# Prologue rework: finer load semaphores, weight staging moved between stack buffers, and first-batch layernorm started before weight preparation

A Trainium2 kernel in raw Bass, reviewed for correctness before it was run.

## The reference

~~~python
import numpy as np
import jax
import jax.numpy as jnp
def _softmax(x, axis=-1):
    return jax.nn.softmax(x, axis=axis)
def _gelu(x):
    return jax.nn.gelu(x, approximate=True)
def _silu(x):
    return jax.nn.silu(x)
def _sigmoid(x):
    return jax.nn.sigmoid(x)
def _layernorm(x, axis=-1, eps=1e-05):
    m = jnp.mean(x, axis=axis, keepdims=True)
    v = jnp.var(x, axis=axis, keepdims=True)
    return (x - m) / jnp.sqrt(v + eps)
def _scatter_add(tgt, idx, src, axis=0):
    return tgt.at[idx].add(src)
def _segment_sum(src, seg, n):
    return jax.ops.segment_sum(src, seg, n)
kernel_name = 'mk_cond_seq_d1_seqx_r4_96e6b1'
def setup_inputs(seed: int=0):
    np.random.seed(seed)
    _w = jnp.asarray
    def _rec_inputs():
        import jax
        import jax.numpy as jnp
        _rk = jax.random.key(seed)
        x = 7.22e-05 + 1 * jax.random.normal(jax.random.fold_in(_rk, 1), (8, 512, 256), jnp.float32)
        _lenS = 512 - jax.random.randint(jax.random.fold_in(_rk, 7), (8,), 0, max(1, 512 // 4) + 1, jnp.int32)
        _lenS2 = 512 - jax.random.randint(jax.random.fold_in(_rk, 8), (8,), 0, max(1, 512 // 4) + 1, jnp.int32)
        cond_1024 = 0.00782532 + 1.00527 * jax.random.normal(jax.random.fold_in(_rk, 11), (8, 256), jnp.float32)
        return (x, cond_1024)
    x, cond_1024 = _rec_inputs()
    def _L0_cond_setup():
        import jax, jax.numpy as jnp
        import numpy as np
        H = 256
        NH = 16
        DH = H // NH
        MLP = 4 * H
        EPS = 1e-05
        def _ln(x):
            m = jnp.mean(x, axis=-1, keepdims=True)
            v = jnp.mean((x - m) ** 2, axis=-1, keepdims=True)
            return (x - m) * jax.lax.rsqrt(v + EPS)
        def _modulate(x, shift, scale):
            return x * (1.0 + scale[:, None, :]) + shift[:, None, :]
        key = jax.random.key(seed)
        ks = jax.random.split(key, 12)
        s = 1.0 / np.sqrt(H)
        inp = {'x': jax.random.normal(ks[0], (8, 256, H), jnp.float32), 'c': jax.random.normal(ks[1], (8, H), jnp.float32), 'Wc': jax.random.normal(ks[2], (H, 6 * H), jnp.float32) * s, 'bc': jnp.zeros((6 * H,), jnp.float32), 'Wq': jax.random.normal(ks[3], (H, H), jnp.float32) * s, 'bq': jnp.zeros((H,), jnp.float32), 'Wk': jax.random.normal(ks[4], (H, H), jnp.float32) * s, 'bk': jnp.zeros((H,), jnp.float32), 'Wv': jax.random.normal(ks[5], (H, H), jnp.float32) * s, 'bv': jnp.zeros((H,), jnp.float32), 'Wo': jax.random.normal(ks[6], (H, H), jnp.float32) * s, 'bo': jnp.zeros((H,), jnp.float32), 'W1': jax.random.normal(ks[7], (H, MLP), jnp.float32) * s, 'b1': jnp.zeros((MLP,), jnp.float32), 'W2': jax.random.normal(ks[8], (MLP, H), jnp.float32) * (1.0 / np.sqrt(MLP)), 'b2': jnp.zeros((H,), jnp.float32)}
        return inp
    _L0_cond_all = _L0_cond_setup()
    _L0_cond_in = {k: v for k, v in _L0_cond_all.items() if k in ('Wc', 'bc', 'Wq', 'bq', 'Wk', 'bk', 'Wv', 'bv', 'Wo', 'bo', 'W1', 'b1', 'W2', 'b2')}
    del _L0_cond_all
    return {'x': x, 'cond_1024': cond_1024, 'L0_cond_Wc': _L0_cond_in['Wc'], 'L0_cond_bc': _L0_cond_in['bc'], 'L0_cond_Wq': _L0_cond_in['Wq'], 'L0_cond_bq': _L0_cond_in['bq'], 'L0_cond_Wk': _L0_cond_in['Wk'], 'L0_cond_bk': _L0_cond_in['bk'], 'L0_cond_Wv': _L0_cond_in['Wv'], 'L0_cond_bv': _L0_cond_in['bv'], 'L0_cond_Wo': _L0_cond_in['Wo'], 'L0_cond_bo': _L0_cond_in['bo'], 'L0_cond_W1': _L0_cond_in['W1'], 'L0_cond_b1': _L0_cond_in['b1'], 'L0_cond_W2': _L0_cond_in['W2'], 'L0_cond_b2': _L0_cond_in['b2']}
def reference(x, cond_1024, L0_cond_Wc, L0_cond_bc, L0_cond_Wq, L0_cond_bq, L0_cond_Wk, L0_cond_bk, L0_cond_Wv, L0_cond_bv, L0_cond_Wo, L0_cond_bo, L0_cond_W1, L0_cond_b1, L0_cond_W2, L0_cond_b2):
    import jax
    import jax.numpy as jnp
    def _L0_cond_ref(x, c, Wc, bc, Wq, bq, Wk, bk, Wv, bv, Wo, bo, W1, b1, W2, b2):
        import jax, jax.numpy as jnp
        import numpy as np
        H = 256
        NH = 16
        DH = H // NH
        MLP = 4 * H
        EPS = 1e-05
        def _ln(x):
            m = jnp.mean(x, axis=-1, keepdims=True)
            v = jnp.mean((x - m) ** 2, axis=-1, keepdims=True)
            return (x - m) * jax.lax.rsqrt(v + EPS)
        def _modulate(x, shift, scale):
            return x * (1.0 + scale[:, None, :]) + shift[:, None, :]
        B, S, _ = x.shape
        c6 = jax.nn.silu(c) @ Wc + bc
        sh_msa, sc_msa, g_msa, sh_mlp, sc_mlp, g_mlp = jnp.split(c6, 6, axis=-1)
        xm = _modulate(_ln(x), sh_msa, sc_msa)
        q = (xm @ Wq + bq).reshape(B, S, NH, DH)
        k = (xm @ Wk + bk).reshape(B, S, NH, DH)
        v = (xm @ Wv + bv).reshape(B, S, NH, DH)
        q = q / DH
        w = jnp.einsum('bqhc,bkhc->bhqk', q, k)
        w = jax.nn.softmax(w, axis=-1)
        y = jnp.einsum('bhqk,bkhc->bqhc', w, v).reshape(B, S, H)
        x = x + g_msa[:, None, :] * (y @ Wo + bo)
        xm2 = _modulate(_ln(x), sh_mlp, sc_mlp)
        h = jax.nn.gelu(xm2 @ W1 + b1, approximate=False)
        x = x + g_mlp[:, None, :] * (h @ W2 + b2)
        return x
    x = _L0_cond_ref(x, cond_1024, L0_cond_Wc, L0_cond_bc, L0_cond_Wq, L0_cond_bq, L0_cond_Wk, L0_cond_bk, L0_cond_Wv, L0_cond_bv, L0_cond_Wo, L0_cond_bo, L0_cond_W1, L0_cond_b1, L0_cond_W2, L0_cond_b2)
    return x
_drawn_inputs = setup_inputs
def setup_inputs(seed=0):
    import zlib
    import numpy as np
    out = dict(_drawn_inputs(seed))
    spreads = {'L0_cond_bc': (0.0, 0.1),
     'L0_cond_bq': (0.0, 2.0),
     'L0_cond_bk': (0.0, 2.0),
     'L0_cond_bv': (0.0, 0.1),
     'L0_cond_bo': (0.0, 0.1),
     'L0_cond_b1': (0.0, 0.1),
     'L0_cond_b2': (0.0, 0.1)}
    factors = {}
    for name, (base, spread) in spreads.items():
        noise = np.random.default_rng([zlib.crc32(name.encode()), seed]).standard_normal(out[name].shape)
        drawn = base * np.exp(spread * noise) if base else spread * noise
        out[name] = jnp.asarray(drawn.astype(out[name].dtype))
    for name, factor in factors.items():
        out[name] = (out[name] * factor).astype(out[name].dtype)
    return out
~~~

## The kernel before

This version passed the check below.

Parts that the change does not touch are left out, as marked.

~~~python
from contextlib import ExitStack
import concourse.bass as bass
from concourse import mybir
F32 = mybir.dt.float32
F32R = mybir.dt.float32r
BF16 = mybir.dt.bfloat16
ALU = mybir.AluOpType
ACT = mybir.ActivationFunctionType
AXX = mybir.AxisListType.X
NB, S, H = 8, 512, 256
NH, DH = 16, 16
MLP = 4 * H
P = 128
KC = H // P
TT = S // P
JT = MLP // P
QPARTS = (0, 0, 1, 1, 0, 2)
KPARTS = (0, 1, 0, 1, 2, 0)
NSLOT = len(QPARTS)
MROW = NSLOT * DH
KROWS = MROW + 2
G = 4
NG = NH // G
STEPS = NG * TT
EPS = 1e-5
QK_BANKS = (4, 5, 2, 3)
C_BLOCKS = (1, 1) + (3,) * (STEPS - 2)
TURN_BLOCKS, QK_BLOCKS, V_BLOCKS = (1, 1), (0, 1, 0, 1), (0, 1, 0, 1)
UP_BLOCKS, DOWN_BLOCKS = (1, 1, 1), (2, 2, 2, 2, 2, 1, 0, 0)
assert sum(map(sum, (C_BLOCKS, TURN_BLOCKS, QK_BLOCKS, V_BLOCKS, UP_BLOCKS, DOWN_BLOCKS))) == NH * TT
HB, HR = 2, 3
SH1, SC1, G1, SH2, SC2, G2 = range(6)
def dit_block(nc, x, c, Wc, bc, Wq, bq, Wk, bk, Wv, bv, Wo, bo, W1, b1, W2, b2, out,
              c6_scr, parts_scr, y_scr, r_scr):
    with ExitStack() as ctx:
        def sb(name, shape, dt=F32):
            return ctx.enter_context(nc.sbuf_tensor(name, shape, dt))
        def sem(name):
            return ctx.enter_context(nc.semaphore(name))
        ps = ctx.enter_context(nc.psum_tensor("ps", [P, 8, 512], F32))
# ... lines 41 to 60 left out
        z = [z1, z1]
        zh = [sb(f"zh{n}", [P, KC, S], F32R) for n in (1, 2)]
        zl = [sb(f"zl{n}", [P, KC, S], F32R) for n in (1, 2)]
        qst = [sb(f"qst{n}", [P, NH, S], BF16) for n in (0, 1)]
        kst = [sb(f"kst{n}", [P, NH, S], BF16) for n in (0, 1)]
        stage = qst[1][:].rearrange("p h s -> p (h s)").bitcast(F32).rearrange("p (n f) -> p n f", n=2)
        vaug = [sb(f"vaug{n}", [P, TT, NH, 2 * DH]) for n in (0, 1)]
        mx = sb("mx", [P, TT, NH])
        mrow = sb("mrow", [NH, 2, S], BF16)
        prob = sb("prob", [P, 2, G, S])
        prob_flat = prob[:].rearrange("p n g s -> p (n g s)")
        parts = prob_flat[:, 0:6 * S].bitcast(BF16).rearrange("p (j n s) -> p j n s", j=4, n=3)
        rest = prob_flat[:, 6 * S:8 * S].rearrange("p (n s) -> p n s", n=2)
        yc = sb("yc", [P, KC, S])
# ... lines 75 to 82 left out
        xd = sb("xd", [P, TT, H])
        x1 = sb("x1", [P, TT, H])
        hb = z1
        hh = sb("hh", [P, HR, S], F32R)
        hl = sb("hl", [P, HR, S], F32R)
        osb = xn[1]
        w_loaded, w_split, c6_loaded = sem("w_loaded"), sem("w_split"), sem("c6_loaded")
        c6_written, warm_set = sem("c6_written"), sem("warm_set")
        const_set, ident_set, prep_dve, prep_pe, prep_act = (
            sem("const_set"), sem("ident_set"), sem("prep_dve"), sem("prep_pe"), sem("prep_act"))
        xa_loaded = sem("xa_loaded")
        xd_loaded = sem("xd_loaded")
        ga_loaded = sem("ga_loaded")
# ... lines 96 to 98 left out
        xn_done = [sem(f"xn_done{n}") for n in (1, 2)]
        tp_done = [sem(f"tp_done{n}") for n in (1, 2)]
        z_done = [sem(f"z_done{n}") for n in (1, 2)]
        zh_done = [sem(f"zh_done{n}") for n in (1, 2)]
# ... lines 103 to 152 left out
        def runs(i, lag):
            return not isinstance(i, int) or 0 <= i + lag < NB
        def later(i, lag, n):
            return not isinstance(i, int) or i + lag >= n
        def early(i):
            return isinstance(i, int) and i < 0
        block = ctx.enter_context(nc.Block())
        @block.sync
        def _(sp):
            sp.dma_start(stage[0:NB, 1, 0:H], c).then_inc(c6_loaded, 16)
            sp.dma_start(stage[0:NB, 1, 256:256 + 6 * H], bc.rearrange("(o f) -> o f", o=1).broadcast_to([NB, 6 * H]))\
                .then_inc(c6_loaded, 16)
            wc_sb = vaug[0][:].rearrange("p t h d -> p (t h d)")
            sp.dma_start(wc_sb[:, 0:1536], Wc[0:P, :]).then_inc(c6_loaded, 16)
            sp.dma_start(qst[0][:].rearrange("p h s -> p (h s)").bitcast(F32)[:, 0:1536], Wc[P:H, :]).then_inc(c6_loaded, 16)
            for n, w in enumerate((Wq, Wk, Wv, Wo)):
                sp.dma_start(stage[:, 0, n * 512:(n + 1) * 512].rearrange("p (c f) -> p c f", c=KC),
                             w.rearrange("(c p) f -> p c f", p=P)).then_inc(w_loaded, 16)
            sp.dma_start(kst[0][:].rearrange("p h s -> p (h s)").bitcast(F32)[:, 0:2048].rearrange("p (c f) -> p c f", c=KC),
                         W1.rearrange("(c p) f -> p c f", p=P)).then_inc(w_loaded, 16)
            sp.dma_start(kst[0][:].rearrange("p h s -> p (h s)").bitcast(F32)[:, 2048:4096].rearrange("p (c f) -> p c f", c=JT),
                         W2.rearrange("(c p) f -> p c f", p=P)).then_inc(w_loaded, 16)
            at = 0
            for b, rows in ((bq, KC), (bk, KC), (bv, KC), (b1, JT)):
                sp.dma_start(stage[at:at + rows, 1, 1792:1920], b.rearrange("(c p) -> c p", p=P)).then_inc(w_loaded, 16)
                at += rows
            for d, b in ((bo_b, bo), (b2_b, b2)):
                sp.dma_start(d[:], b.rearrange("(o f) -> o f", o=1).broadcast_to([P, H])).then_inc(w_loaded, 16)
            sp.wait_ge(prep_dve, 4)
            sp.dma_start(c6_scr[:], stage[0:NB, 1, 256:256 + 6 * H]).then_inc(c6_written, 16)
            sp.wait_ge(c6_written, 16)
            def step(i, par):
                if runs(i, 2):
                    b = i + 2
                    if later(i, 2, 1):
                        sp.wait_ge(tp_done[0], b)
                    sp.dma_start(xa[:], x[bass.ds(b, 1)].rearrange("o (t p) f -> p (o t) f", p=P)).then_inc(xa_loaded, 16)
                if runs(i, 0):
                    if later(i, 0, 1):
                        sp.wait_ge(x1_done, i)
                    sp.dma_start(xd[:], x[bass.ds(i, 1)].rearrange("o (t p) f -> p (o t) f", p=P)).then_inc(xd_loaded, 16)
                    sp.dma_start(ga[:], c6_scr[bass.ds(i, 1), G1 * H:(G1 + 1) * H].broadcast_to([P, H])).then_inc(ga_loaded, 16)
                if runs(i, -1):
                    if later(i, -1, 1):
                        sp.wait_ge(o_gated, i - 1)
                    sp.dma_start(gm[:], c6_scr[bass.ds(i - 1, 1), G2 * H:(G2 + 1) * H].broadcast_to([P, H])).then_inc(gm_loaded, 16)
                if runs(i, 0):
                    for g in range(NG):
                        sp.wait_ge(y_evac, NG * i + g + 1)
                        sp.dma_start(y_scr[G * g:G * (g + 1)].rearrange("h r s -> (h r) s"), ysb[:, g % 2, :]).then_inc(y_written[g % 2], 16)
                    for n in range(2):
                        sp.wait_ge(y_written[n], 32 * i + 32)
                    sp.dma_start(den, y_scr[:, DH, :].rearrange("h (a s) -> h a s", s=NH * S // P)).then_inc(yc_loaded, 16)
                    sp.wait_ge(xg_done, i + 1)
                    for k in range(KC):
                        sp.dma_start(yc[:, k, :], y_scr[8 * k:8 * k + 8, 0:DH, :]).then_inc(yc_loaded, 16)
                def write_parts(b, j):
                    sp.wait_ge(part_l, 4 * b + j + 1)
# ... lines 211 to 213 left out
                def load_stack(b, w):
                    sp.wait_ge(parts_written[w], 32 * b + 32)
                    for slot in range(NSLOT):
                        stk, which = (qst, QPARTS) if w == 0 else (kst, KPARTS)
                        sp.dma_start(stk[par][slot * DH:(slot + 1) * DH, :, :],
                                     parts_scr[w, which[slot]].rearrange("(h d) s -> d h s", d=DH)).then_inc(stack_loaded, 16)
                if runs(i, 2):
                    write_parts(i + 2, 0)
                    write_parts(i + 2, 1)
                    if early(i):
                        load_stack(i + 2, 0)
                if runs(i, 0):
                    sp.wait_ge(rec_done, i + 1)
# ... lines 227 to 230 left out
                if runs(i, 0):
                    sp.wait_ge(r_written, 16 * i + 16)
                    for k in range(KC):
                        sp.dma_start(rb[:, k, :], r_scr[8 * k:8 * k + 8].unsqueeze(1).broadcast_to([8, DH, S])).then_inc(rb_loaded, 16)
                if runs(i, 2):
                    if not early(i):
# ... lines 237 to 247 left out
            schedule(step, sp)
            sp.wait_ge(out_written, 16 * NB)
        @block.gpsimd
        def _(pool):
            pool.memset(ident[:], 0.0).then_inc(ident_set, 1)
            pool.wait_ge(ident_set, 1)
            pool.affine_select(out=ident[:], in_=ident[:], compare_op=ALU.not_equal, fill=1.0, base=0,
                               pattern=[[-1, P]], channel_multiplier=1).then_inc(ident_set, 1)
            pool.memset(warm[:], 0.0).then_inc(warm_set, 1)
            pool.memset(mhalf[:], -0.5).then_inc(const_set, 1)
            pool.wait_ge(const_set, 1)
            pool.memset(kst[1][MROW:KROWS, :, :], -1.0).then_inc(const_set, 1)
            pool.wait_ge(const_set, 2)
            pool.memset(vaug[1][:, :, :, DH:], 1.0).then_inc(const_set, 1)
            pool.wait_ge(w_split, 1)
            pool.tensor_tensor(wqkvo[1][:].rearrange("p n c f -> p (n c f)"), stage[:, 0, :],
                               wqkvo[0][:].rearrange("p n c f -> p (n c f)").bitcast(F32), ALU.subtract).then_inc(const_set, 1)
            kf = kst[0][:].rearrange("p h s -> p (h s)").bitcast(F32)
            pool.wait_ge(w_split, 3)
            pool.tensor_tensor(w1[1][:].rearrange("p c f -> p (c f)"), kf[:, 0:2048],
                               w1[0][:].rearrange("p c f -> p (c f)").bitcast(F32), ALU.subtract).then_inc(const_set, 1)
            pool.tensor_tensor(w2[1][:].rearrange("p c f -> p (c f)"), kf[:, 2048:4096],
                               w2[0][:].rearrange("p c f -> p (c f)").bitcast(F32), ALU.subtract).then_inc(const_set, 1)
            pool.wait_ge(const_set, 6)
            pool.memset(kst[0][MROW:KROWS, :, :], -1.0).then_inc(const_set, 1)
            pool.wait_ge(const_set, 7)
            pool.wait_ge(prep_pe, 2)
            pool.memset(vaug[0][:, :, :, DH:], 1.0).then_inc(const_set, 1)
            def norm(n, b):
                pool.wait_ge(stat_done[n], 3 * b + 3)
                pool.tensor_tensor(rstd[n][:], vare[n][:], mhalf[:], ALU.pow).then_inc(rstd_done[n], 1)
            def z_lo(n, b):
                pool.wait_ge(zh_done[n], 2 * b + 2)
                pool.tensor_tensor(zl[n][:], z[n][:], zh[n][:].bitcast(F32), ALU.subtract).then_inc(zl_done[n], 1)
            def step(i, par):
                if runs(i, -1):
                    norm(1, i - 1)
                if runs(i, 2):
                    norm(0, i + 2)
                if runs(i, -1):
                    pool.wait_ge(gm_loaded, 16 * i)
                    pool.wait_ge(yh_done, i)
                    pool.wait_ge(yl_done, i)
                    pool.tensor_tensor(gbias, gm[:], b2_b[:], ALU.mult).then_inc(gb2_done, 1)
                    pool.wait_ge(gb2_done, i)
                    pool.wait_ge(xn_done[1], i)
                    pool.tensor_tensor(x1[:], x1[:], gbias.unsqueeze(1).broadcast_to([P, TT, H]), ALU.add).then_inc(x1g_done, 1)
                if runs(i, 0):
                    pool.wait_ge(ga_loaded, 16 * i + 16)
                    if later(i, 0, 1):
                        pool.wait_ge(x1g_done, i)
                    pool.tensor_tensor(gbias, ga[:], bo_b[:], ALU.mult).then_inc(gbo_done, 1)
                    pool.wait_ge(gbo_done, i + 1)
                    pool.wait_ge(xd_loaded, 16 * i + 16)
                    pool.tensor_tensor(xd[:], xd[:], gbias.unsqueeze(1).broadcast_to([P, TT, H]), ALU.add).then_inc(xg_done, 1)
                if runs(i, 2):
                    b = i + 2
                    for j in range(4):
                        if j == 1 and runs(i, -1):
                            z_lo(1, i - 1)
                        pool.wait_ge(part_m, 4 * b + j + 1)
                        pool.tensor_tensor(parts[:, j, 2, :], rest[:, j % 2, :], parts[:, j, 1, :], ALU.subtract).then_inc(part_l, 1)
                elif runs(i, -1):
                    z_lo(1, i - 1)
                if runs(i, -1):
                    b = i - 1
                    for j in range(JT):
                        pool.wait_ge(hh_done, JT * b + j + 1)
                        pool.tensor_tensor(hl[:, j % HR, :], hb[:, j % HB, :], hh[:, j % HR, :].bitcast(F32), ALU.subtract).then_inc(hl_done, 1)
            schedule(step, pool)
        @block.scalar
        def _(act):
            act.wait_ge(warm_set, 1)
            act.wait_ge(prep_pe, 1)
            act.activation(z[0][:, 0, 0:KC * NB], ps[:, 0, 0:KC * NB], ACT.Exp, scale=-1.0).then_inc(prep_act, 1)
            def load_table(func):
                act.activation(warm[:, 1:2], warm[:, 0:1], func)
            def modulate(n, b, banks, shift, scale):
                act.wait_ge(tp_done[n], b + 1)
                if n == 1 and later(b, 3, 3) and (not isinstance(b, int) or b + 3 < NB):
                    act.wait_ge(zl_done[0], b + 4)
                if n == 0 and later(b, -4, 0):
                    act.wait_ge(hl_done, JT * (b - 3))
                if n == 1 and later(b, -1, 0):
                    act.wait_ge(hl_done, JT * b)
                if n == 0 and later(b, 0, 1):
                    act.wait_ge(zl_done[0], b)
                for k in range(KC):
                    act.activation(z[n][:, k, :], ps[:, banks + k, :], ACT.Identity, bias=mod[:, 2 * shift + k, bass.ds(b, 1)],
                                   scale=mod[:, 2 * scale + k, bass.ds(b, 1)]).then_inc(z_done[n], 1)
            def evacuate_y(b, g):
                act.wait_ge(pv_done, STEPS * b + TT * g + TT)
                if g >= 2:
                    act.wait_ge(y_written[g % 2], 32 * b + 16)
                elif later(b, 0, 1):
                    act.wait_ge(yn_done, b)
                act.activation(ysb[:, g % 2, :], ps[:, 4 + g % 2, :], ACT.Copy).then_inc(y_evac, 1)
            def step(i, par):
                if runs(i, 0):
                    for w in range(2):
                        act.wait_ge(parts_written[w], 32 * (i + 2) if runs(i, 1) else 32 * NB)
                    for s in range(STEPS):
                        for p in range(2):
                            act.wait_ge(st_done, 32 * i + 2 * s + p + 1)
                            if s >= 2:
                                act.wait_ge(pv_done, STEPS * i + s - 1)
                            elif later(i, 0, 1):
                                act.wait_ge(pv_done, STEPS * i)
                            act.activation(prob[:, s % 2, 2 * p:2 * p + 2, :], ps[:, 2 * p:2 * p + 2, :], ACT.Exp,
                                           scale=1.0 / DH).then_inc(exp_done, 1)
                        if s >= 5 and s % TT == 1:
                            evacuate_y(i, s // TT - 1)
                if runs(i, 2):
                    modulate(0, i + 2, 2, SH1, SC1)
                if runs(i, 0):
                    evacuate_y(i, NG - 1)
                if runs(i, -1):
                    modulate(1, i - 1, 0, SH2, SC2)
                if runs(i, 2):
                    b = i + 2
                    for j in range(4):
                        act.wait_ge(qk_done, 4 * b + j + 1)
                        if j % 2 == 0 and later(i, 2, 1) and not runs(i, 0):
                            act.wait_ge(parts_written[j // 2], 32 * b)
                        act.activation(parts[:, j, 0, :], ps[:, QK_BANKS[j], :], ACT.Identity,
                                       bias=bqk[:, j // 2, j % 2:j % 2 + 1]).then_inc(part_h, 1)
                    for n in range(2):
                        act.wait_ge(v_done, 2 * b + n + 1)
                        act.activation(vaug[par][:, 2 * n:2 * n + 2, :, 0:DH],
                                       ps[:, 4 + n, :].rearrange("p (t h d) -> p t h d", t=2, d=DH), ACT.Copy).then_inc(vaug_done, 1)
                if runs(i, -1):
                    b = i - 1
                    load_table(ACT.Gelu)
                    for j in range(JT):
                        act.wait_ge(w1_done, JT * b + j + 1)
                        if j >= HB:
                            act.wait_ge(hl_done, JT * b + j - HB + 1)
                        else:
                            act.wait_ge(zl_done[1], i)
                        act.activation(hb[:, j % HB, :], ps[:, 4 + j % 2, :], ACT.Gelu, bias=b1_t[:, j:j + 1]).then_inc(gelu_done, 1)
                    if runs(i, 1):
                        load_table(ACT.Exp)
            schedule(step, act)
        @block.tensor
        def _(pe):
            def three(out_, ah, al, bh, bl, start, stop=True):
                for n, (a, b) in enumerate(((ah, bh), (ah, bl), (al, bh))):
                    m = pe.matmul(out_, a, b, start=start and n == 0, stop=stop and n == 2, skip_group_check=True)
                return m
            pe.wait_ge(ident_set, 2)
            pe.wait_ge(c6_loaded, 64)
            for k in range(KC):
                m = pe.transpose(ps[:, 0, k * NB:(k + 1) * NB], stage[0:NB, 1, k * P:(k + 1) * P], ident[0:NB, 0:NB])
            m.then_inc(prep_pe, 1)
            pe.wait_ge(prep_dve, 3)
            wc = [vaug[0][:].rearrange("p t h d -> p (t h d)"), qst[0][:].rearrange("p h s -> p (h s)").bitcast(F32)]
            for n in range(3):
                for k in range(KC):
                    m = pe.matmul(ps[0:NB, 1 + n, :], z[0][:, 1, k * NB:(k + 1) * NB], wc[k][:, n * 512:(n + 1) * 512],
                                  start=k == 0, stop=k == KC - 1)
            m.then_inc(prep_pe, 1)
            pe.wait_ge(prep_dve, 4)
            for n in range(12):
                m = pe.transpose(ps[:, 4, n * NB:(n + 1) * NB], stage[0:NB, 1, 256 + n * P:256 + (n + 1) * P], ident[0:NB, 0:NB])
            pe.wait_ge(w_loaded, 12 * 16)
            nb = 3 * KC + JT
            m = pe.transpose(ps[:, 4, 96:96 + nb], stage[0:nb, 1, 1792:1920], ident[0:nb, 0:nb])
            m.then_inc(prep_pe, 1)
            pe.wait_ge(prep_dve, 7)
            pe.wait_ge(const_set, 8)
            def transposes(n, b, bank):
                pe.wait_ge(xn_done[n], b + 1)
                for k in range(KC):
                    for t in range(TT):
                        m = pe.transpose(ps[:, bank + k, t * P:(t + 1) * P], xn[n][:, t, k * P:(k + 1) * P], ident[:])
                m.then_inc(tp_done[n], 1)
            block_at = [0]
            def scores(i, par, blocks, banks=(6, 7)):
# ... lines 426 to 443 left out
            def pv(b, par, s):
                g, kt = s // TT, s % TT
                pe.wait_ge(exp_done, 32 * b + 2 * s + 2)
                if kt == 0:
                    if g >= 2:
                        pe.wait_ge(y_evac, NG * b + g - 1)
                    elif later(b, 0, 1):
                        pe.wait_ge(x1_gated, b)
                for q in range(G):
                    m = pe.matmul(ps[32 * q:32 * q + 32, 4 + g % 2, :], vaug[par][:, kt, G * g + q, :], prob[:, s % 2, q, :],
                                  start=kt == 0, stop=kt == TT - 1, skip_group_check=True)
                m.then_inc(pv_done, 1)
            def step(i, par):
                has_b, has_c, has_a, has_mlp = runs(i, 1), runs(i, 0), runs(i, 2), runs(i, -1)
                others = (lambda n: 0) if early(i) else (lambda n: n)
                if has_c:
                    pe.wait_ge(m_loaded, 32 * (i + 1))
                    pe.wait_ge(vaug_done, 2 * (i + 2) if has_b else 2 * NB)
                    pe.wait_ge(part_l, 4 * (i + 2) if has_b else 4 * NB)
                    if later(i, 0, 2):
                        pe.wait_ge(o_gated, i - 1)
                    for s in range(STEPS):
                        g, kt = s // TT, s % TT
                        for p in range(2):
                            if s:
                                pe.wait_ge(exp_done, 32 * i + 2 * s - 1 + p)
                            for q in (2 * p, 2 * p + 1):
                                m = pe.matmul(ps[:, q, :], kst[par][0:KROWS, G * g + q, kt * P:(kt + 1) * P],
                                              qst[par][0:KROWS, G * g + q, :], start=True, stop=True)
                            m.then_inc(st_done, 1)
# ... lines 474 to 484 left out
                scores(i, par, others(TURN_BLOCKS[0]))
                if has_mlp:
                    transposes(1, i - 1, 0)
                scores(i, par, others(TURN_BLOCKS[1]))
                if has_a:
                    b = i + 2
                    for w in range(2):
                        for m in range(2):
                            if w == 0 and has_c:
                                pe.wait_ge(y_evac, NG * (i + 1) + m - 1)
                            for k in range(KC):
                                if w == 0 and m == 0:
                                    pe.wait_ge(zh_done[0], 2 * b + k + 1)
                                for n in range(2):
                                    pe.matmul(ps[:, QK_BANKS[2 * w + m], :], wqkvo[n][:, w, k, m * P:(m + 1) * P], zh[0][:, k, :],
                                              start=k == 0 and n == 0, stop=False)
                        pe.wait_ge(zl_done[0], b + 1)
                        for m in range(2):
# ... lines 503 to 519 left out
                if has_mlp:
                    b = i - 1
                    def up(j):
                        if j >= 2:
                            pe.wait_ge(gelu_done, JT * b + j - 1)
                        elif j == 0:
                            pe.wait_ge(zh_done[1], 2 * i)
# ... lines 527 to 529 left out
                            else:
                                pe.wait_ge(y_evac, NG * (i + 1) if has_c else NG * NB)
                        for k in range(KC):
                            f = slice(j * P, (j + 1) * P)
# ... lines 534 to 536 left out
                    def down(j):
                        pe.wait_ge(hl_done, JT * b + j + 1)
                        if j == 0:
                            pe.wait_ge(rest_done, 4 * (i + 3) if has_a else 4 * NB)
                        for t in range(TT):
                            f = slice(t * P, (t + 1) * P)
# ... lines 543 to 561 left out
                if has_c:
                    pe.wait_ge(yh_done, i + 1)
                    pe.wait_ge(yl_done, i + 1)
                    if has_mlp:
                        pe.wait_ge(gelu_done, JT * i)
                    elif has_a:
                        pe.wait_ge(vaug_done, 2 * (i + 3))
# ... lines 569 to 577 left out
        def _(dve):
            dve.wait_ge(prep_act, 1)
            e = z[0][:, 0, 0:KC * NB]
            dve.tensor_scalar(e, e, 1.0, None, ALU.add).then_inc(prep_dve, 1)
            dve.wait_ge(prep_dve, 1)
            dve.reciprocal(z[0][:, 0, 64:64 + KC * NB], e).then_inc(prep_dve, 1)
            dve.wait_ge(prep_dve, 2)
            dve.tensor_tensor(z[0][:, 1, 0:KC * NB], ps[:, 0, 0:KC * NB], z[0][:, 0, 64:64 + KC * NB], ALU.mult).then_inc(prep_dve, 1)
            dve.wait_ge(prep_pe, 2)
            c6 = stage[0:NB, 1, 256:256 + 6 * H]
            dve.tensor_tensor(c6, ps[0:NB, 1:4, :].rearrange("p n f -> p (n f)"), c6, ALU.add).then_inc(prep_dve, 1)
            dve.wait_ge(w_loaded, 12 * 16)
            dve.tensor_copy(wqkvo[0][:].rearrange("p n c f -> p (n c f)"), stage[:, 0, :]).then_inc(w_split, 1)
            kf = kst[0][:].rearrange("p h s -> p (h s)").bitcast(F32)
            dve.tensor_copy(w1[0][:].rearrange("p c f -> p (c f)"), kf[:, 0:2048]).then_inc(w_split, 1)
            dve.tensor_copy(w2[0][:].rearrange("p c f -> p (c f)"), kf[:, 2048:4096]).then_inc(w_split, 1)
            dve.wait_ge(prep_pe, 3)
            dve.tensor_copy(mod[:].rearrange("p n b -> p (n b)"), ps[:, 4, 0:12 * NB]).then_inc(prep_dve, 1)
            dve.wait_ge(prep_dve, 5)
            for n in (SC1, SC2):
                m = dve.tensor_scalar(mod[:, 2 * n:2 * n + 2, :], mod[:, 2 * n:2 * n + 2, :], 1.0, None, ALU.add)
            m.then_inc(prep_dve, 1)
            dve.tensor_copy(bias_t[:], ps[:, 4, 96:96 + 3 * KC + JT]).then_inc(prep_dve, 1)
            dve.wait_ge(prep_dve, 7)
            def statistics(n, b, src, t):
                if t == 0:
                    if later(b, 0, 1):
                        dve.wait_ge(xn_done[n], b)
                    if n == 1:
                        dve.wait_ge(x1_done, b + 1)
                    else:
                        dve.wait_ge(xa_loaded, 16 * (b + 1))
                m = dve.bn_stats(stats[n][:, t, :], src[:, t, :])
                if t == TT - 1:
                    m.then_inc(stat_done[n], 1)
            def variance(n, b):
                dve.wait_ge(stat_done[n], 3 * b + 1)
                dve.memset(vare[n][:], EPS)
# ... lines 616 to 618 left out
                dve.wait_ge(stat_done[n], 3 * b + 2)
                dve.tensor_tensor(vare[n][:], mv[n][:, :, 1], vare[n][:], ALU.add).then_inc(stat_done[n], 1)
            def normalise(n, b, src, t):
                if t == 0:
                    dve.wait_ge(rstd_done[n], b + 1)
# ... lines 624 to 626 left out
                m = dve.tensor_scalar(xn[n][:, t, :], src[:, t, :], mv[n][:, t, 0:1], rstd[n][:, t:t + 1],
                                      ALU.subtract, ALU.mult)
                if t == TT - 1:
                    m.then_inc(xn_done[n], 1)
            def norm_piece(n, b, src, k):
                if k < TT:
                    statistics(n, b, src, k)
                elif k == TT:
                    variance(n, b)
                elif k > TT:
                    normalise(n, b, src, k - TT - 1)
            block_at = [0]
            def row_max(i, blocks, banks=(6, 7)):
                if not runs(i, 1):
                    return
                for _ in range(blocks):
                    n = block_at[0]
                    block_at[0] = (n + 1) % (NH * TT)
                    if n == 0 and later(i, 1, 1):
                        dve.wait_ge(mt_done, i + 1)
                    dve.wait_ge(s_done, 64 * (i + 1) + n + 1)
# ... lines 648 to 653 left out
            def step(i, par):
                has_b, has_c, has_a, has_mlp = runs(i, 1), runs(i, 0), runs(i, 2), runs(i, -1)
                others = (lambda n: 0) if early(i) else (lambda n: n)
                def maxima_rows():
# ... lines 658 to 663 left out
                    dve.wait_ge(mrow_done, 2 * (i + 1) + 1)
                    dve.tensor_tensor(mrow[:, 1, :], ps[0:NH, 6, :], mrow[:, 0, :], ALU.subtract).then_inc(mrow_done, 1)
                ln2 = {2: (0, 1), 3: (2, 3), 4: (4,), 7: (5, 6), 8: (7, 8)}
                ln1 = {5: (0, 1), 6: (2, 3), 9: (4,), 12: (5, 6), 13: (7, 8)}
                for s in range(STEPS):
                    for n in range(3):
                        if has_c:
                            row_max(i, min(1, max(0, C_BLOCKS[s] - n)))
                        if n < 2:
                            if has_mlp:
                                for k in ln2.get(s, ())[n:n + 1]:
                                    norm_piece(1, i - 1, x1, k)
                            if has_a:
                                for k in ln1.get(s, ())[n:n + 1]:
                                    norm_piece(0, i + 2, xa, k)
                row_max(i, others(TURN_BLOCKS[0]))
                if has_a:
                    z_hi(0, i + 2)
                    dve.wait_ge(zh_done[0], 2 * (i + 3))
                    dve.tensor_tensor(zl[0][:], z[0][:], zh[0][:].bitcast(F32), ALU.subtract).then_inc(zl_done[0], 1)
                row_max(i, others(TURN_BLOCKS[1]))
                if has_mlp:
                    z_hi(1, i - 1)
                def rest_of(b, j):
# ... lines 688 to 690 left out
                    dve.scalar_tensor_tensor(out=rest[:, j % 2, :], in0=ps[:, QK_BANKS[j], :], scalar=bqk[:, j // 2, j % 2:j % 2 + 1],
                                             in1=parts[:, j, 0, :], op0=ALU.add, op1=ALU.subtract).then_inc(rest_done, 1)
                    dve.wait_ge(rest_done, 4 * b + j + 1)
                    dve.tensor_copy(parts[:, j, 1, :], rest[:, j % 2, :]).then_inc(part_m, 1)
                for j in range(4):
                    if j == 3:
                        row_max(i, others(QK_BLOCKS[3] + sum(V_BLOCKS[0:2])))
                    if has_a:
                        rest_of(i + 2, j)
                    if j == 1 and has_c:
                        dve.wait_ge(yc_loaded, 48 * (i + 1))
                        dve.reciprocal(rec, den).then_inc(rec_done, 1)
                    if j < 3:
                        row_max(i, others(QK_BLOCKS[j]))
                row_max(i, others(sum(V_BLOCKS[2:4])))
                def y_norm(part):
                    if part == 0:
                        dve.wait_ge(rb_loaded, 32 * (i + 1))
                        dve.tensor_tensor(yc[:], yc[:], rb[:], ALU.mult).then_inc(yn_done, 1)
                    if part == 1:
                        dve.wait_ge(v_done, 2 * (i + 3) if has_a else 2 * NB)
                        dve.wait_ge(yn_done, i + 1)
                        for k in range(KC):
                            m = dve.tensor_scalar(yh[:, k, :], yc[:, k, :], bv_t[:, k:k + 1], None, ALU.add)
                        m.then_inc(yh_done, 1)
                    if part == 2:
# ... lines 717 to 721 left out
                if has_mlp:
                    b = i - 1
                    row_max(i, UP_BLOCKS[0])
                    for j in range(JT):
                        dve.wait_ge(gelu_done, JT * b + j + 1)
                        if j >= HR:
                            dve.wait_ge(w2_done, JT * b + j - HR + 1)
                        elif later(i, -1, 1):
                            dve.wait_ge(w2_done, JT * b)
                        dve.tensor_copy(hh[:, j % HR, :], hb[:, j % HB, :]).then_inc(hh_done, 1)
                        if j + 1 < len(UP_BLOCKS):
# ... lines 733 to 737 left out
                        if j >= 5 and has_c:
                            y_norm(j - 5)
                    dve.wait_ge(w2_done, JT * i)
                    dve.tensor_tensor(osb[:], ps[:, 0:TT, 0:H], gm[:].unsqueeze(1).broadcast_to([P, TT, H]), ALU.mult).then_inc(o_gated, 1)
                    dve.wait_ge(o_gated, i)
                    dve.wait_ge(x1g_done, i)
                    dve.tensor_tensor(osb[:], osb[:], x1[:], ALU.add).then_inc(o_done, 1)
                else:
                    if early(i):
# ... lines 747 to 753 left out
                if has_c:
# ... lines 755 to 758 left out
                    dve.tensor_tensor(x1[:], ps[:, 4:6, :].rearrange("p n (t f) -> p (n t) f", t=2),
                                      ga[:].unsqueeze(1).broadcast_to([P, TT, H]), ALU.mult).then_inc(x1_gated, 1)
                    dve.wait_ge(x1_gated, i + 1)
                    dve.tensor_tensor(x1[:], x1[:], xd[:], ALU.add).then_inc(x1_done, 1)
            schedule(step, dve)
_INS = ["x", "cond_1024"] + ["L0_cond_" + n for n in ("Wc", "bc", "Wq", "bq", "Wk", "bk", "Wv", "bv", "Wo", "bo", "W1", "b1", "W2", "b2")]
def kernel(**inputs):
# ... lines 766 to 771 left out
    for name in _INS:
        a = _np.ascontiguousarray(inputs[name])
        arrays[f"in_{name}_dram"] = a
        args.append(nc.dram_tensor(f"in_{name}_dram", a.shape, _mybir.dt.from_np(a.dtype), kind="ExternalInput").ap())
    args.append(nc.dram_tensor("out_0_dram", (NB, S, H), _mybir.dt.float32, kind="ExternalOutput").ap())
    args.append(nc.dram_tensor("c6_scratch", (NB, 6 * H), _mybir.dt.float32).ap())
    args.append(nc.dram_tensor("parts_scratch", (2, 3, H, S), _mybir.dt.bfloat16).ap())
    args.append(nc.dram_tensor("y_scratch", (NH, 2 * DH, S), _mybir.dt.float32).ap())
    args.append(nc.dram_tensor("r_scratch", (NH, S), _mybir.dt.float32).ap())
# ... lines 781 to 784 left out
~~~

## The change

The change shortens the prologue. Each group of loads gets its own semaphore, x[0] is fetched early, and the first batch's statistics and normalisation run while weights are still arriving. W1 and W2 are staged in `kst[1]` instead of `kst[0]`, so batch 0 can fill its stack without waiting for the MLP weight split. That split moves to step -1, and the waits that stood in front of the whole pipeline move to the first use of each buffer.

~~~diff
--- before.py
+++ after.py
@@ -63,9 +63,12 @@
         zl = [sb(f"zl{n}", [P, KC, S], F32R) for n in (1, 2)]
         qst = [sb(f"qst{n}", [P, NH, S], BF16) for n in (0, 1)]
         kst = [sb(f"kst{n}", [P, NH, S], BF16) for n in (0, 1)]
         stage = qst[1][:].rearrange("p h s -> p (h s)").bitcast(F32).rearrange("p (n f) -> p n f", n=2)
+        mlp_stage = kst[1][:].rearrange("p h s -> p (h s)").bitcast(F32)
         vaug = [sb(f"vaug{n}", [P, TT, NH, 2 * DH]) for n in (0, 1)]
+        wc_half = [vaug[0][:].rearrange("p t h d -> p (t h d)")[:, 0:6 * H],
+                   qst[0][:].rearrange("p h s -> p (h s)").bitcast(F32)[:, 0:6 * H]]
         mx = sb("mx", [P, TT, NH])
         mrow = sb("mrow", [NH, 2, S], BF16)
         prob = sb("prob", [P, 2, G, S])
         prob_flat = prob[:].rearrange("p n g s -> p (n g s)")
@@ -85,9 +88,10 @@
         hb = z1
         hh = sb("hh", [P, HR, S], F32R)
         hl = sb("hl", [P, HR, S], F32R)
         osb = xn[1]
-        w_loaded, w_split, c6_loaded = sem("w_loaded"), sem("w_split"), sem("c6_loaded")
+        c_loaded, wc_loaded, bc_loaded, bias_loaded = sem("c_loaded"), sem("wc_loaded"), sem("bc_loaded"), sem("bias_loaded")
+        wqkvo_loaded, wmlp_loaded, w_split = sem("wqkvo_loaded"), sem("wmlp_loaded"), sem("w_split")
         c6_written, warm_set = sem("c6_written"), sem("warm_set")
         const_set, ident_set, prep_dve, prep_pe, prep_act = (
             sem("const_set"), sem("ident_set"), sem("prep_dve"), sem("prep_pe"), sem("prep_act"))
         xa_loaded = sem("xa_loaded")
@@ -158,35 +162,33 @@
             return isinstance(i, int) and i < 0
         block = ctx.enter_context(nc.Block())
         @block.sync
         def _(sp):
-            sp.dma_start(stage[0:NB, 1, 0:H], c).then_inc(c6_loaded, 16)
+            sp.dma_start(stage[0:NB, 1, 0:H], c).then_inc(c_loaded, 16)
+            for k in range(KC):
+                sp.dma_start(wc_half[k], Wc[k * P:(k + 1) * P, :]).then_inc(wc_loaded, 16)
+            sp.dma_start(xa[:], x[0].rearrange("(t p) f -> p t f", p=P)).then_inc(xa_loaded, 16)
             sp.dma_start(stage[0:NB, 1, 256:256 + 6 * H], bc.rearrange("(o f) -> o f", o=1).broadcast_to([NB, 6 * H]))\
-                .then_inc(c6_loaded, 16)
-            wc_sb = vaug[0][:].rearrange("p t h d -> p (t h d)")
-            sp.dma_start(wc_sb[:, 0:1536], Wc[0:P, :]).then_inc(c6_loaded, 16)
-            sp.dma_start(qst[0][:].rearrange("p h s -> p (h s)").bitcast(F32)[:, 0:1536], Wc[P:H, :]).then_inc(c6_loaded, 16)
+                .then_inc(bc_loaded, 16)
             for n, w in enumerate((Wq, Wk, Wv, Wo)):
                 sp.dma_start(stage[:, 0, n * 512:(n + 1) * 512].rearrange("p (c f) -> p c f", c=KC),
-                             w.rearrange("(c p) f -> p c f", p=P)).then_inc(w_loaded, 16)
-            sp.dma_start(kst[0][:].rearrange("p h s -> p (h s)").bitcast(F32)[:, 0:2048].rearrange("p (c f) -> p c f", c=KC),
-                         W1.rearrange("(c p) f -> p c f", p=P)).then_inc(w_loaded, 16)
-            sp.dma_start(kst[0][:].rearrange("p h s -> p (h s)").bitcast(F32)[:, 2048:4096].rearrange("p (c f) -> p c f", c=JT),
-                         W2.rearrange("(c p) f -> p c f", p=P)).then_inc(w_loaded, 16)
+                             w.rearrange("(c p) f -> p c f", p=P)).then_inc(wqkvo_loaded, 16)
             at = 0
             for b, rows in ((bq, KC), (bk, KC), (bv, KC), (b1, JT)):
-                sp.dma_start(stage[at:at + rows, 1, 1792:1920], b.rearrange("(c p) -> c p", p=P)).then_inc(w_loaded, 16)
+                sp.dma_start(stage[at:at + rows, 1, 1792:1920], b.rearrange("(c p) -> c p", p=P)).then_inc(bias_loaded, 16)
                 at += rows
+            sp.dma_start(mlp_stage[:, 0:2048].rearrange("p (c f) -> p c f", c=KC), W1.rearrange("(c p) f -> p c f", p=P))\
+                .then_inc(wmlp_loaded, 16)
+            sp.dma_start(mlp_stage[:, 2048:4096].rearrange("p (c f) -> p c f", c=JT), W2.rearrange("(c p) f -> p c f", p=P))\
+                .then_inc(wmlp_loaded, 16)
             for d, b in ((bo_b, bo), (b2_b, b2)):
-                sp.dma_start(d[:], b.rearrange("(o f) -> o f", o=1).broadcast_to([P, H])).then_inc(w_loaded, 16)
+                sp.dma_start(d[:], b.rearrange("(o f) -> o f", o=1).broadcast_to([P, H])).then_inc(wmlp_loaded, 16)
             sp.wait_ge(prep_dve, 4)
             sp.dma_start(c6_scr[:], stage[0:NB, 1, 256:256 + 6 * H]).then_inc(c6_written, 16)
-            sp.wait_ge(c6_written, 16)
             def step(i, par):
-                if runs(i, 2):
+                if runs(i, 2) and later(i, 2, 1):
                     b = i + 2
-                    if later(i, 2, 1):
-                        sp.wait_ge(tp_done[0], b)
+                    sp.wait_ge(tp_done[0], b)
                     sp.dma_start(xa[:], x[bass.ds(b, 1)].rearrange("o (t p) f -> p (o t) f", p=P)).then_inc(xa_loaded, 16)
                 if runs(i, 0):
                     if later(i, 0, 1):
                         sp.wait_ge(x1_done, i)
@@ -216,8 +218,13 @@
                     for slot in range(NSLOT):
                         stk, which = (qst, QPARTS) if w == 0 else (kst, KPARTS)
                         sp.dma_start(stk[par][slot * DH:(slot + 1) * DH, :, :],
                                      parts_scr[w, which[slot]].rearrange("(h d) s -> d h s", d=DH)).then_inc(stack_loaded, 16)
+                if early(i) and later(i, 2, 1):
+                    sp.wait_ge(c6_written, 16)
+                    sp.wait_ge(prep_pe, 4)
+                    sp.wait_ge(w_split, 4)
+                    sp.wait_ge(const_set, 6)
                 if runs(i, 2):
                     write_parts(i + 2, 0)
                     write_parts(i + 2, 1)
                     if early(i):
@@ -255,25 +262,20 @@
                                pattern=[[-1, P]], channel_multiplier=1).then_inc(ident_set, 1)
             pool.memset(warm[:], 0.0).then_inc(warm_set, 1)
             pool.memset(mhalf[:], -0.5).then_inc(const_set, 1)
             pool.wait_ge(const_set, 1)
-            pool.memset(kst[1][MROW:KROWS, :, :], -1.0).then_inc(const_set, 1)
+            pool.memset(kst[0][MROW:KROWS, :, :], -1.0).then_inc(const_set, 1)
             pool.wait_ge(const_set, 2)
             pool.memset(vaug[1][:, :, :, DH:], 1.0).then_inc(const_set, 1)
-            pool.wait_ge(w_split, 1)
-            pool.tensor_tensor(wqkvo[1][:].rearrange("p n c f -> p (n c f)"), stage[:, 0, :],
-                               wqkvo[0][:].rearrange("p n c f -> p (n c f)").bitcast(F32), ALU.subtract).then_inc(const_set, 1)
-            kf = kst[0][:].rearrange("p h s -> p (h s)").bitcast(F32)
-            pool.wait_ge(w_split, 3)
-            pool.tensor_tensor(w1[1][:].rearrange("p c f -> p (c f)"), kf[:, 0:2048],
-                               w1[0][:].rearrange("p c f -> p (c f)").bitcast(F32), ALU.subtract).then_inc(const_set, 1)
-            pool.tensor_tensor(w2[1][:].rearrange("p c f -> p (c f)"), kf[:, 2048:4096],
-                               w2[0][:].rearrange("p c f -> p (c f)").bitcast(F32), ALU.subtract).then_inc(const_set, 1)
-            pool.wait_ge(const_set, 6)
-            pool.memset(kst[0][MROW:KROWS, :, :], -1.0).then_inc(const_set, 1)
-            pool.wait_ge(const_set, 7)
-            pool.wait_ge(prep_pe, 2)
-            pool.memset(vaug[0][:, :, :, DH:], 1.0).then_inc(const_set, 1)
+            pool.wait_ge(const_set, 3)
+            def mlp_weights():
+                pool.wait_ge(w_split, 4)
+                pool.tensor_tensor(w1[1][:].rearrange("p c f -> p (c f)"), mlp_stage[:, 0:2048],
+                                   w1[0][:].rearrange("p c f -> p (c f)").bitcast(F32), ALU.subtract).then_inc(const_set, 1)
+                pool.tensor_tensor(w2[1][:].rearrange("p c f -> p (c f)"), mlp_stage[:, 2048:4096],
+                                   w2[0][:].rearrange("p c f -> p (c f)").bitcast(F32), ALU.subtract).then_inc(const_set, 1)
+                pool.wait_ge(const_set, 6)
+                pool.memset(kst[1][MROW:KROWS, :, :], -1.0).then_inc(const_set, 1)
             def norm(n, b):
                 pool.wait_ge(stat_done[n], 3 * b + 3)
                 pool.tensor_tensor(rstd[n][:], vare[n][:], mhalf[:], ALU.pow).then_inc(rstd_done[n], 1)
             def z_lo(n, b):
@@ -283,8 +285,11 @@
                 if runs(i, -1):
                     norm(1, i - 1)
                 if runs(i, 2):
                     norm(0, i + 2)
+                if early(i) and not later(i, 2, 1):
+                    pool.wait_ge(prep_pe, 2)
+                    pool.memset(vaug[0][:, :, :, DH:], 1.0).then_inc(const_set, 1)
                 if runs(i, -1):
                     pool.wait_ge(gm_loaded, 16 * i)
                     pool.wait_ge(yh_done, i)
                     pool.wait_ge(yl_done, i)
@@ -306,8 +311,10 @@
                         if j == 1 and runs(i, -1):
                             z_lo(1, i - 1)
                         pool.wait_ge(part_m, 4 * b + j + 1)
                         pool.tensor_tensor(parts[:, j, 2, :], rest[:, j % 2, :], parts[:, j, 1, :], ALU.subtract).then_inc(part_l, 1)
+                    if early(i) and later(i, 2, 1):
+                        mlp_weights()
                 elif runs(i, -1):
                     z_lo(1, i - 1)
                 if runs(i, -1):
                     b = i - 1
@@ -357,8 +364,10 @@
                                            scale=1.0 / DH).then_inc(exp_done, 1)
                         if s >= 5 and s % TT == 1:
                             evacuate_y(i, s // TT - 1)
                 if runs(i, 2):
+                    if not later(i, 2, 1):
+                        act.wait_ge(prep_dve, 7)
                     modulate(0, i + 2, 2, SH1, SC1)
                 if runs(i, 0):
                     evacuate_y(i, NG - 1)
                 if runs(i, -1):
@@ -394,28 +403,26 @@
                 for n, (a, b) in enumerate(((ah, bh), (ah, bl), (al, bh))):
                     m = pe.matmul(out_, a, b, start=start and n == 0, stop=stop and n == 2, skip_group_check=True)
                 return m
             pe.wait_ge(ident_set, 2)
-            pe.wait_ge(c6_loaded, 64)
+            pe.wait_ge(c_loaded, 16)
             for k in range(KC):
                 m = pe.transpose(ps[:, 0, k * NB:(k + 1) * NB], stage[0:NB, 1, k * P:(k + 1) * P], ident[0:NB, 0:NB])
             m.then_inc(prep_pe, 1)
             pe.wait_ge(prep_dve, 3)
-            wc = [vaug[0][:].rearrange("p t h d -> p (t h d)"), qst[0][:].rearrange("p h s -> p (h s)").bitcast(F32)]
+            pe.wait_ge(wc_loaded, 16 * KC)
             for n in range(3):
                 for k in range(KC):
-                    m = pe.matmul(ps[0:NB, 1 + n, :], z[0][:, 1, k * NB:(k + 1) * NB], wc[k][:, n * 512:(n + 1) * 512],
+                    m = pe.matmul(ps[0:NB, 1 + n, :], z[0][:, 1, k * NB:(k + 1) * NB], wc_half[k][:, n * 512:(n + 1) * 512],
                                   start=k == 0, stop=k == KC - 1)
             m.then_inc(prep_pe, 1)
             pe.wait_ge(prep_dve, 4)
             for n in range(12):
                 m = pe.transpose(ps[:, 4, n * NB:(n + 1) * NB], stage[0:NB, 1, 256 + n * P:256 + (n + 1) * P], ident[0:NB, 0:NB])
-            pe.wait_ge(w_loaded, 12 * 16)
+            m.then_inc(prep_pe, 1)
+            pe.wait_ge(bias_loaded, 64)
             nb = 3 * KC + JT
-            m = pe.transpose(ps[:, 4, 96:96 + nb], stage[0:nb, 1, 1792:1920], ident[0:nb, 0:nb])
-            m.then_inc(prep_pe, 1)
-            pe.wait_ge(prep_dve, 7)
-            pe.wait_ge(const_set, 8)
+            pe.transpose(ps[:, 5, 0:nb], stage[0:nb, 1, 1792:1920], ident[0:nb, 0:nb]).then_inc(prep_pe, 1)
             def transposes(n, b, bank):
                 pe.wait_ge(xn_done[n], b + 1)
                 for k in range(KC):
                     for t in range(TT):
@@ -456,8 +463,10 @@
             def step(i, par):
                 has_b, has_c, has_a, has_mlp = runs(i, 1), runs(i, 0), runs(i, 2), runs(i, -1)
                 others = (lambda n: 0) if early(i) else (lambda n: n)
                 if has_c:
+                    if not later(i, 0, 1):
+                        pe.wait_ge(const_set, 7)
                     pe.wait_ge(m_loaded, 32 * (i + 1))
                     pe.wait_ge(vaug_done, 2 * (i + 2) if has_b else 2 * NB)
                     pe.wait_ge(part_l, 4 * (i + 2) if has_b else 4 * NB)
                     if later(i, 0, 2):
@@ -487,8 +496,11 @@
                     transposes(1, i - 1, 0)
                 scores(i, par, others(TURN_BLOCKS[1]))
                 if has_a:
                     b = i + 2
+                    if not later(i, 2, 1):
+                        pe.wait_ge(w_split, 2)
+                        pe.wait_ge(prep_dve, 7)
                     for w in range(2):
                         for m in range(2):
                             if w == 0 and has_c:
                                 pe.wait_ge(y_evac, NG * (i + 1) + m - 1)
@@ -582,24 +594,8 @@
             dve.wait_ge(prep_dve, 1)
             dve.reciprocal(z[0][:, 0, 64:64 + KC * NB], e).then_inc(prep_dve, 1)
             dve.wait_ge(prep_dve, 2)
             dve.tensor_tensor(z[0][:, 1, 0:KC * NB], ps[:, 0, 0:KC * NB], z[0][:, 0, 64:64 + KC * NB], ALU.mult).then_inc(prep_dve, 1)
-            dve.wait_ge(prep_pe, 2)
-            c6 = stage[0:NB, 1, 256:256 + 6 * H]
-            dve.tensor_tensor(c6, ps[0:NB, 1:4, :].rearrange("p n f -> p (n f)"), c6, ALU.add).then_inc(prep_dve, 1)
-            dve.wait_ge(w_loaded, 12 * 16)
-            dve.tensor_copy(wqkvo[0][:].rearrange("p n c f -> p (n c f)"), stage[:, 0, :]).then_inc(w_split, 1)
-            kf = kst[0][:].rearrange("p h s -> p (h s)").bitcast(F32)
-            dve.tensor_copy(w1[0][:].rearrange("p c f -> p (c f)"), kf[:, 0:2048]).then_inc(w_split, 1)
-            dve.tensor_copy(w2[0][:].rearrange("p c f -> p (c f)"), kf[:, 2048:4096]).then_inc(w_split, 1)
-            dve.wait_ge(prep_pe, 3)
-            dve.tensor_copy(mod[:].rearrange("p n b -> p (n b)"), ps[:, 4, 0:12 * NB]).then_inc(prep_dve, 1)
-            dve.wait_ge(prep_dve, 5)
-            for n in (SC1, SC2):
-                m = dve.tensor_scalar(mod[:, 2 * n:2 * n + 2, :], mod[:, 2 * n:2 * n + 2, :], 1.0, None, ALU.add)
-            m.then_inc(prep_dve, 1)
-            dve.tensor_copy(bias_t[:], ps[:, 4, 96:96 + 3 * KC + JT]).then_inc(prep_dve, 1)
-            dve.wait_ge(prep_dve, 7)
             def statistics(n, b, src, t):
                 if t == 0:
                     if later(b, 0, 1):
                         dve.wait_ge(xn_done[n], b)
@@ -634,8 +630,31 @@
                 elif k == TT:
                     variance(n, b)
                 elif k > TT:
                     normalise(n, b, src, k - TT - 1)
+            for t in range(TT):
+                statistics(0, 0, xa, t)
+            variance(0, 0)
+            dve.wait_ge(prep_pe, 2)
+            dve.wait_ge(bc_loaded, 16)
+            c6 = stage[0:NB, 1, 256:256 + 6 * H]
+            dve.tensor_tensor(c6, ps[0:NB, 1:4, :].rearrange("p n f -> p (n f)"), c6, ALU.add).then_inc(prep_dve, 1)
+            for t in range(TT):
+                normalise(0, 0, xa, t)
+            dve.wait_ge(prep_pe, 3)
+            dve.tensor_copy(mod[:].rearrange("p n b -> p (n b)"), ps[:, 4, 0:12 * NB]).then_inc(prep_dve, 1)
+            dve.wait_ge(prep_dve, 5)
+            for n in (SC1, SC2):
+                m = dve.tensor_scalar(mod[:, 2 * n:2 * n + 2, :], mod[:, 2 * n:2 * n + 2, :], 1.0, None, ALU.add)
+            m.then_inc(prep_dve, 1)
+            dve.wait_ge(wqkvo_loaded, 64)
+            dve.tensor_copy(wqkvo[0][:].rearrange("p n c f -> p (n c f)"), stage[:, 0, :]).then_inc(w_split, 1)
+            dve.wait_ge(w_split, 1)
+            dve.tensor_tensor(wqkvo[1][:].rearrange("p n c f -> p (n c f)"), stage[:, 0, :],
+                              wqkvo[0][:].rearrange("p n c f -> p (n c f)").bitcast(F32), ALU.subtract).then_inc(w_split, 1)
+            dve.wait_ge(prep_pe, 4)
+            dve.tensor_copy(bias_t[:], ps[:, 5, 0:3 * KC + JT]).then_inc(prep_dve, 1)
+            dve.wait_ge(prep_dve, 7)
             block_at = [0]
             def row_max(i, blocks, banks=(6, 7)):
                 if not runs(i, 1):
                     return
@@ -672,9 +691,9 @@
                         if n < 2:
                             if has_mlp:
                                 for k in ln2.get(s, ())[n:n + 1]:
                                     norm_piece(1, i - 1, x1, k)
-                            if has_a:
+                            if has_a and later(i, 2, 1):
                                 for k in ln1.get(s, ())[n:n + 1]:
                                     norm_piece(0, i + 2, xa, k)
                 row_max(i, others(TURN_BLOCKS[0]))
                 if has_a:
@@ -702,8 +721,12 @@
                         dve.reciprocal(rec, den).then_inc(rec_done, 1)
                     if j < 3:
                         row_max(i, others(QK_BLOCKS[j]))
                 row_max(i, others(sum(V_BLOCKS[2:4])))
+                if early(i) and later(i, 2, 1):
+                    dve.wait_ge(wmlp_loaded, 64)
+                    dve.tensor_copy(w1[0][:].rearrange("p c f -> p (c f)"), mlp_stage[:, 0:2048]).then_inc(w_split, 1)
+                    dve.tensor_copy(w2[0][:].rearrange("p c f -> p (c f)"), mlp_stage[:, 2048:4096]).then_inc(w_split, 1)
                 def y_norm(part):
                     if part == 0:
                         dve.wait_ge(rb_loaded, 32 * (i + 1))
                         dve.tensor_tensor(yc[:], yc[:], rb[:], ALU.mult).then_inc(yn_done, 1)
~~~

## The check

The check is the build for the chip, then a run in the instruction-level simulator with its race detector on. The run must end, and the outputs must be finite and agree with the reference within bounds. The ways it can end:

A. it passes
B. a data race: two accesses to the same memory (SBUF, PSUM or DRAM) that nothing orders, a PSUM bank conflict among them
C. a semaphore race: a wait that different increments can meet, or an increment or clear that is not ordered with a wait and can change what the wait sees
D. deadlock or hang: instructions wait on each other for ever, whether the build finds the cycle, the simulator stops, or the run times out
E. NaN or inf turns up in an output or on the way
F. wrong values: finite, but they differ from the reference by more than the check allows
G. a read of memory that was never written or still holds another tile's data, or an access out of bounds
H. the build refuses the kernel: no space, an operand or instruction that the hardware rules do not allow, or a check of the builder such as low-precision accumulation
I. the chip stops the program with an error

## The review, before the run

The early steps are i = -2 (batch 0) and i = -1 (batch 1). Batch 0 should use the parity-0 buffers and batch 1 the parity-1 buffers.

**Load counts.** Every wait on the new load semaphores asks for the full total of its semaphore.
- `c_loaded` 16, `bc_loaded` 16, and `wc_loaded` 2×16 = 32.
- `wqkvo_loaded` 4×16 = 64 and `bias_loaded` 4×16 = 64.
- `wmlp_loaded` covers W1, W2, bo and b2: 64.
- `xa_loaded` reaches 16 in the prologue. Step -2 skips its load and step -1 brings it to 32, as `statistics(0, 1)` needs.

**prep_dve and prep_pe.** `prep_dve` counts silu 1–3, c6 4, mod 5, mod+1 6 and `bias_t` 7. `prep_pe` counts c transpose 1, Wc matmul 2, mod transposes 3 and bias transpose 4. DVE waits for 2, 3 and 4 in that order, and each PE step needs only `prep_dve` 3 or 4, already issued. There is no cycle.

**First layernorm.** `statistics` and `variance` bring `stat_done[0]` to 3. Pool `norm(0, 0)` then gives `rstd_done[0]` 1, and DVE normalises. Pool blocks on `prep_pe` 2 only after `norm`. DVE skips the batch-0 pieces in the step through `has_a and later(i, 2, 1)`, so nothing is counted twice.

**PSUM.**
- c6 is read from banks 1–3 before PE passes `prep_dve` 4. Transposes into banks 2–3 come later.
- The bias transpose moved to bank 5, so PE may write it while DVE reads bank 4.
- QK overwrites banks 4 and 5 only after `pe.wait_ge(prep_dve, 7)`, when both reads are done.

**stage (`qst[1]`).** Batch 1's stack load overwrites it. Before that, sp waits for `c6_written` 16, `prep_pe` 4 and `w_split` 4. These cover the c6 store, the bias transpose and both wqkvo reads. The `ga` reads of `c6_scr` come later on the same queue.

**mlp_stage (`kst[1]`).** DVE copies it (`w_split` 3, 4) and Pool subtracts (`const_set` 5, 6). sp waits for `w_split` 4 and `const_set` 6 before loading rows 0–95. Pool waits for 6 before its memset of rows 96–97, which is disjoint in partitions.

**Deadlock at step -1.** sp holds `write_parts(1, ...)` until the MLP split is done.
- DVE reaches that split after `rest_of(1, 0..3)`. ACT there needs `parts_written` ≥ 32, which batch 0 supplies in step -2.
- The four part slots hold batch 1 without any store.
- The xa load precedes the new sp waits.
- Early `row_max` counts are zero before the split.

So DVE and Pool finish without sp.

**const_set.** mhalf 1, `kst[0]` 2, `vaug[1]` 3, `vaug[0]` 4, w1 5, w2 6, `kst[1]` 7. All come from Pool in order. PE waits for 7 at i = 0, before the first P·V matmul and the first MLP matmul at i = 1. `wqkvo[1]` is covered by `w_split` 2 before QK.

**bo_b and b2_b.** Pool reads them after `w_split` 4, and DVE incremented that after `wmlp_loaded` 64.

**qst[0] and vaug[0] holding Wc.** sp's `prep_dve` 4 follows `prep_pe` 2, so the stack load is safe. The `vaug[0]` memset waits for `prep_pe` 2.

**Least trusted place.** `pool.memset(vaug[0][:, :, :, DH:], 1.0)` is no longer ordered before ACT's write of `vaug[0][..., 0:DH]`. The visible chain to `v_done` does not pass through Pool after that memset. The two interleave, columns 16–31 against 0–15 of every 32, but share no byte. PE reads both only after `vaug_done` and `const_set` 7. An exact overlap test finds no race; one based on bounding intervals would.

**Numerics.** The splits use the same formula. `wqkvo[1]` merely moves from Pool to DVE, which already writes F32R for `zl[0]`. Views fit: 1536 ≤ 2048 columns, and 2048 + 2048 = 4096.

Chances: A 82, B 7, C 2, D 4, E 1, F 1, G 1, H 1, I 1.

Forecast: A

## The result

The version passed the check.

## Which parts matter

Each of these was run through the same check:

- the change without its part at lines 638 to 706 (from `block_at = [0]`) of the kernel before: deadlocked ("DeadlockException: Deadlock detected! / simulate(): machine quiescent with 59 timeline(s) still parked — deadlock: /   core 0 I-2227: parked on DeviceAcquire { device: Engine { engine: PE, component: WAIT_STAGE }, role: OTHER, parts: DeviceParts { mask: 65535, mode: 0 } }")

## Why

The version passed, so nothing in it raced, hung or gave wrong values in the simulator. The orderings below are read from the printed code. Only the DVE part has a run of its own.

**The DVE part.** Leaving out lines 638 to 706 removes three things: the new DVE prologue after the `norm_piece` definition, the `later(i, 2, 1)` guard on the first layernorm, and the w1/w2 split in step -1. The old prologue stays deleted, so nothing increments `prep_dve` past 3.

In code order, PE meets `pe.wait_ge(prep_dve, 4)` right after its Wc matmuls. The only increment that could satisfy it is on the DVE `tensor_tensor` into `c6`, which is gone. The run reported 59 parked timelines and printed one, I-2227, parked on acquiring PE's `WAIT_STAGE`. The message names no semaphore; by the code, this is the first PE wait that can never be met. The run shows that the part as a whole is needed, and does not test its three pieces apart.

**`mod` and `z1` at batch 0.** PE no longer waits for `prep_dve` 7 before its first transposes, so `tp_done` no longer proves that `mod` is ready. The added `act.wait_ge(prep_dve, 7)` does. It also orders the reuse of `z1`, as `tp_done` still does, because PE passes `prep_dve` 4 before those transposes: `z = [z1, z1]`, and the Wc matmuls read `z[0][:, 1, ...]`. They raise `prep_pe` to 2, DVE waits for that before increment 4, and increment 7 follows. Without this wait ACT could read `mod` too early (not run).

**`stage` (`qst[1]`) and `mlp_stage` (`kst[1]`).** Batch 1 loads its stacks over both. In step -1, sp waits for `c6_written` 16, `prep_pe` 4, `w_split` 4 and `const_set` 6. Together these end the c6 store, the PE transposes of c6 and the biases, the DVE reads and the two Pool subtracts.

Pool's `const_set` order is 2 for `kst[0]`, 3 for `vaug[1]`, 4 for `vaug[0]`, 5 and 6 for the subtracts, and 7 for `kst[1]`. Pool waits for 6 before the last memset, so 6 cannot be reached with a subtract unfinished.

**Place of the sp waits.** In step -1 they stand after the xa load. DVE's batch-1 statistics need `xa_loaded` 32, and they precede the w1/w2 split in DVE's order. With the waits above the load, DVE would wait for sp's load while sp waited for `w_split` 4: a cycle (not run).

**Batch-0 layernorm.** DVE runs its pieces once, in the prologue. The guard `has_a and later(i, 2, 1)` skips them at i = -2. Without it `stat_done[0]` would reach 6 in batch 0, and Pool's `norm(0, 1)`, which waits for 6, could start before batch 1's variance (not run).

**Weights and banks.** PE waits for `w_split` 2 and `prep_dve` 7 before the first QK matmuls, so both halves of `wqkvo` are written and the DVE reads of banks 4 and 5 are over. The bias transpose uses bank 5 while DVE may be reading bank 4.

**`vaug[0]`.** Pool's memset fills columns `DH:` and ACT writes `0:DH`. They share no byte, and PE waits for `const_set` 7 and `vaug_done` before reading. The detector accepted this.

The evidence does not settle whether each added wait is necessary, nor what lies in the left-out lines.

## On a chip

The pass says nothing of whether the prologue became faster on a chip; no timing is shown. Each wait on the split load semaphores asks for the semaphore's full total; the Trainium skill's page "DMA: Bandwidth & Descriptors" says that for one DMA only the full 16 shows that all its data has landed. The rounding of F32R operands on silicon rests on nothing shown.

## The review in hindsight

The forecast was right. The deciding step was the trace of step -1: "The xa load precedes the new sp waits", together with the DVE split coming after the batch-1 parts, which closes the deadlock question as far as the printed lines show. The count of `const_set` through 7 and the list of what sp's four waits cover closed the reuse of `qst[1]` and `kst[1]`.

There is one real gap. The review never mentions `act.wait_ge(prep_dve, 7)`. Once PE drops its own wait for 7, that line orders ACT's first modulate after the writes of `mod`. Asking what the deleted PE wait had protected, and for which engine, would have led there.

The place it trusted least, the Pool memset of `vaug[0]` beside ACT's write, rested on the columns being disjoint, and the run raised nothing against it.

## What to carry to other kernels

When a barrier at the head of a pipeline is split up, list every buffer it protected on every engine, including engines that were ordered only through another engine's wait, and find the new line for each. When work moves from a prologue into a step, check that everything it needs is issued before the waits that depend on it. Every semaphore count awaited elsewhere must still have its producer: with the new DVE part removed, the run deadlocked with an instruction parked at PE's `WAIT_STAGE`.
